# Bidirectional state-space layer followed by softmax self-attention with residual

A Trainium2 kernel in raw Bass, and a series of changes to it. Each change is traced through the code, then its result is given.

The kernel first runs `prepare` and `layer0`, which work through 32 tiles of 512 tokens and leave keys, queries, values and a residual in DRAM. `layer1` then takes 32 chunks of 512 queries, each against the 32 key blocks of its image. The tensor engine forms scores in `ps_s`, the scalar engine exponentiates them into `ph` and `probs`, gpsimd forms the low part `pl`, and the tensor engine accumulates the values in `ps_o`. The vector engine computes the row maxima of the next chunk, adds the probabilities in `ps_a`, and finishes the previous chunk through `ps_t`, which serves in turn the column sums, the transposed outputs and the negated row maxima. Within `layer1` the engines are ordered by counting semaphores, several of which are raised at the start so that the first waits pass.

## The inputs

The reference program's inputs, by name, type and shape:

~~~text
x: float32 [4, 64, 64, 256]
L0_conv_norm_g: float32 [256]
L0_conv_norm_b: float32 [256]
L0_conv_in_proj_W: float32 [256, 768]
L0_conv_fwd_xproj_W: float32 [384, 64]
L0_conv_fwd_dt_W: float32 [48, 384]
L0_conv_fwd_dt_b: float32 [384]
L0_conv_fwd_A_log: float32 [384, 8]
L0_conv_fwd_D: float32 [384]
L0_conv_bwd_xproj_W: float32 [384, 64]
L0_conv_bwd_dt_W: float32 [48, 384]
L0_conv_bwd_dt_b: float32 [384]
L0_conv_bwd_A_log: float32 [384, 8]
L0_conv_bwd_D: float32 [384]
L0_conv_dw_kernel: float32 [3, 3, 1, 384]
L0_conv_pw_W: float32 [384, 384]
L0_conv_gate: float32 [384]
L0_conv_out_W: float32 [384, 256]
L0_conv_norm2_g: float32 [256]
L0_conv_norm2_b: float32 [256]
L0_conv_fuse_W1: float32 [256, 512]
L0_conv_fuse_b1: float32 [512]
L0_conv_fuse_W2: float32 [512, 256]
L0_conv_fuse_b2: float32 [256]
L1_conv_Wf: float32 [256, 32]
L1_conv_bf: float32 [32]
L1_conv_Wg: float32 [256, 32]
L1_conv_bg: float32 [32]
L1_conv_Wh: float32 [256, 256]
L1_conv_bh: float32 [256]
L1_conv_Wo: float32 [256, 256]
L1_conv_bo: float32 [256]
L1_conv_gamma: float32 [1]
~~~

## The kernel

This version passes the check below. Parts that the changes do not touch are left out, as marked.

~~~python
from contextlib import ExitStack
import concourse.bass as bass
from concourse import mybir
ALU = mybir.AluOpType
ACT = mybir.ActivationFunctionType
AX = mybir.AxisListType
F32 = mybir.dt.float32
F32R = mybir.dt.float32r
P = 128
B, H, W, C = 4, 64, 64, 256
INNER = 384
STATES = 8
RANK = 48
CK = C // 8
EPS = 1e-5
KB = C // P
CB = INNER // P
TOK = 512
TILES = B * H * W // TOK
PER_IMAGE = H * W // TOK
ROWS = TOK // W
T = 4
SPLIT = 3 * CK
PE_ORDER = """
# ... lines 25 to 28 left out
ACT_ORDER = """
# ... lines 30 to 34 left out
DVE_ORDER = """
# ... lines 36 to 40 left out
POOL_ORDER = """
# ... lines 42 to 45 left out
RATES_BEFORE = "proj"
CHAINS = 2 * STATES
STATE_BANK_BEFORE = {0: 12 - CHAINS, 1: 15 - CHAINS, 2: 14 - CHAINS, 15: 13}
PIECES = 3
RING = 4
QUARTERS = 4
CONV_PARTS = ["conv2a", "conv0b", "conv2c"]
# ... lines 53 to 60 left out
NEXT_JOBS, OWN_JOBS, FRONT_JOBS = (jobs(True, at, False) for at in ((1,), (0,), (0, 1)))
BACK_JOBS = jobs(False, (-1,), False)
FRONT_BANKS, BACK_BANKS, STATE_BANKS = 3, 2, 3
BY_DVE = ("yt", "out", "w2", "fg", "v")
FIRST_HALF = ["p1", "s1", "y1", "p2"]
SECOND_HALF = ["s2", "y2", "z3"]
BANK_OF = {step: (i % FRONT_BANKS if i < len(FRONT_JOBS) - len(FRONT_JOBS) % FRONT_BANKS else 1)
# ... lines 68 to 80 left out
TILE_LIST = [op for q in range(CHAINS) for op in slot_ops(q)]
TILE_OPS = len(TILE_LIST)
# ... lines 83 to 86 left out
def exact(k):
    return isinstance(k, int)
# ... lines 89 to 131 left out
def layer0(nc, keep, x, w, f_d, g_d, v_d, xres_d):
    ctx = ExitStack()
    with ctx:
        def sb(name, shape, dt=F32):
            return ctx.enter_context(nc.sbuf_tensor(name, shape, dt))
        def sem(name):
            return ctx.enter_context(nc.semaphore(name))
# ... lines 139 to 206 left out
        psF = [ctx.enter_context(nc.psum_tensor(f"psF{i}", [P, 512], F32)) for i in range(FRONT_BANKS)]
        psB = [ctx.enter_context(nc.psum_tensor(f"psB{i}", [P, 512], F32)) for i in range(BACK_BANKS)]
        psS = [ctx.enter_context(nc.psum_tensor(f"psS{i}", [P, 512], F32)) for i in range(STATE_BANKS)]
# ... lines 210 to 268 left out
        def _(sp):
            load_back(sp, 0)
            def body(k, par, part):
                g = k - 1
                if part in ("all", "front", "noback") and not (exact(k) and k + 2 > TILES - 1):
                    sp.wait_ge(front_full, front_job(k + 1, "xnth"))
                    load_front(sp, k + 2)
                if part in ("all", "tail", "back"):
                    sp.wait_ge(back_dve, emptied(g, "w21")[1])
                    sp.dma_start(xres_d[g], xb[:, :, :]).then_inc(res_stored, 16)
                    sp.wait_ge(back_dve, emptied(g, "fg0")[1])
                    for dst, r0, parts in ((f_d, 0, (fg_hi, fg_hi, fg_lo)), (g_d, CK, (fg_hi, fg_lo, fg_hi))):
                        for i, src in enumerate(parts):
                            sp.dma_start(dst[g, i * CK:(i + 1) * CK, :],
                                         src[r0:r0 + CK, :].bitcast(F32)).then_inc(fg_stored, 16)
                    if not exact(g) or g < TILES - 1:
                        sp.wait_ge(res_stored, 16 * (g + 1))
                        sp.wait_ge(back_full, back_job(g, "x1t1"))
                        load_back(sp, g + 1)
                    for i in range(2):
                        sp.wait_ge(back_dve, emptied(g, f"v{i}")[1])
                        sp.dma_start(v_d[g, :, 2 * i:2 * i + 2, :], v_st[:, i, :, :].bitcast(F32)).then_inc(v_stored, 16)
            iterations(body)
            sp.wait_ge(res_stored, 16 * TILES)
            sp.wait_ge(fg_stored, 96 * TILES)
            sp.wait_ge(v_stored, 32 * TILES)
        @block.tensor
        def _(pe):
# ... lines 297 to 386 left out
            def back(step, g, par):
# ... lines 388 to 454 left out
                mm.then_inc(back_full, 1)
            def body(k, par, part):
                for step, tile, at in steps(PE_ORDER, k, part):
                    if is_back(step):
                        back(step, tile, 1 - par)
                    else:
                        front(step, tile, 1 - par if at == 1 else par)
            iterations(body)
        @block.scalar
        def _(act):
# ... lines 465 to 579 left out
            def own_terms(k, par):
# ... lines 581 to 584 left out
                for t in (0, T - 1):
                    nc.scalar.activation(y_tok[:, par, t, :], u[:, 0, t, :], ACT.Copy,
                                         scale=direct[:, par, t // (T - 1), 0, :]).then_inc(own_ok, 1)
            def body(k, par, part):
                for step, tile, at in steps(ACT_ORDER, k, part):
                    if exact(k) and k == -1 and step == RATES_BEFORE:
                        turn_rates()
                    if step.startswith("exp"):
                        decays(tile, int(step[3:]))
                    elif step == "ow":
                        own_terms(tile, par)
                    elif is_back(step) or step.startswith("ln2"):
                        back(step, tile, 1 - par)
                    else:
                        front(step, tile, 1 - par if at == 1 else par)
            iterations(body)
        @block.gpsimd
        def _(pool):
            def multiply(f, step, par):
                d, t = "fb".index(step[2]), int(step[3])
                pool.wait_ge(front_out, front_job(f, "dtf3" if d == 0 else "dtb3"))
                if t == 0 and d == 0:
                    pool.wait_ge(front_out, front_job(f, "xk2"))
                if t == 0 and not (exact(f) and f == 0):
                    pool.wait_ge(state_ok, TILE_OPS * f if d == 1 else state_op(f - 1, STATES - 1, "z3"))
                nc.gpsimd.tensor_tensor(u[:, d, t, :], dt[:, par, d, t, :], x_win[:, t, :], ALU.mult).then_inc(u_mul, 1)
            def exponents(k, q, par):
                d, n = q // STATES, q % STATES
                pool.wait_ge(front_out, front_job(k, f"dt{'fb'[d]}3"))
                if not (exact(k) and k == 0 and q < RING):
                    pool.wait_ge(acc_ok, CHAINS * k + q - RING + 1)
                for j in range(1, T):
                    last = nc.gpsimd.tensor_tensor(dec[:, q % RING, j - 1, :], dt[:, par, d, token_of(d, j), :],
                                                   rates[:, d, n, :], ALU.mult)
                last.then_inc(arg_ok, 1)
            def last_step(k, q, par):
                d = q // STATES
                t = token_of(d, T - 1)
                if q == 0:
                    pool.wait_ge(own_ok, 2 * k + 2)
                if q == STATES:
                    pool.wait_ge(state_ok, TILE_OPS * k + TILE_LIST.index((1, "e1")) + 1)
                if not (exact(k) and k == 0 and q == 0):
                    pool.wait_ge(acc_ok, CHAINS * k + q)
                pool.wait_ge(state_ok, state_op(k, q, "z3"))
                nc.gpsimd.tensor_tensor(y_tok[:, par, t, :], y_tok[:, par, t, :], dec[:, q % RING, T - 2, :],
                                        ALU.add).then_inc(acc_ok, 1)
            def body(k, par, part):
                for step, tile, at in steps(POOL_ORDER, k, part):
                    if step.startswith("um"):
                        multiply(tile, step, (1 - par) if at else par)
                    elif step.startswith("arg"):
                        exponents(tile, int(step[3:]), (1 - par) if at else par)
                    elif step.startswith("acc"):
                        last_step(tile, int(step[3:]), (1 - par) if at else par)
            pool.wait_ge(rates_ok, 2)
            iterations(body)
        @block.vector
        def _(dve):
            def norm_step(what, tile, x_in, n, stats, mv, std, shift, ok, std_ok, norm_ok):
                base = 4 * tile
                if what == "stats":
# ... lines 647 to 663 left out
            def front(step, f, par):
# ... lines 665 to 668 left out
                elif step == "gd_mul":
                    dve.wait_ge(front_out, front_job(f, "bct"))
                    nc.vector.tensor_tensor(bcm[:, par, :, :, :], bc[:, par, 0:T:T - 1, :, 0:STATES],
                                            bc[:, par, 0:T:T - 1, :, STATES:2 * STATES], ALU.mult).then_inc(direct_ok, 1)
                elif step == "gd_sum":
                    dve.wait_ge(direct_ok, 2 * f + 1)
                    nc.vector.tensor_reduce(direct[:, par, :, :, :], bcm[:, par, :, :, :], AX.X,
                                            ALU.add).then_inc(direct_ok, 1)
            def back(step, g, par):
                if step.startswith("ln2"):
# ... lines 679 to 686 left out
                if step == "fg0":
                    dve.wait_ge(fg_high, g + 1)
                    nc.vector.scalar_tensor_tensor(fg_lo[0:2 * CK, :], bank[0:2 * CK, :], fg_bias[0:2 * CK, :],
                                                   fg_hi[0:2 * CK, :].bitcast(F32), ALU.add,
                                                   ALU.subtract).then_inc(back_dve, 1)
                    return
                if step.startswith("v"):
                    dve.wait_ge(v_high, 2 * g + i + 1)
                    nc.vector.tensor_tensor(v_st[:, i, :, C:2 * C], bank[:, :].rearrange("p (t c) -> p t c", t=2),
                                            v_st[:, i, :, 0:C].bitcast(F32), ALU.subtract).then_inc(back_dve, 1)
                    return
                dve.wait_ge(back_full, back_job(g, step))
                if step.startswith("yt"):
                    dve.wait_ge(front_out, front_job(g, f"z{i}"))
                    nc.vector.tensor_tensor(y_ch[:, i, :], bank[:, :], q_sb[:, i, :],
                                            ALU.mult).then_inc(back_dve, 1)
                else:
                    half = xb[:, 2 * i:2 * i + 2, :].rearrange("p t c -> p (t c)")
                    if step == "out0":
                        dve.wait_ge(xb_loaded, 16 * T * (g + 1))
                    nc.vector.tensor_tensor(half, bank[:, :], half, ALU.add).then_inc(back_dve, 1)
            def states(k, par, slot, j):
                def scalar(q, t, what):
                    at = q % STATES + (STATES if what == "c" else 0)
                    return bc[:, par, t, q // STATES, at:at + 1]
# ... lines 712 to 718 left out
                def own_term(at):
# ... lines 720 to 725 left out
                    nc.vector.scalar_tensor_tensor(y_tok[:, par, t, :], u[:, d, t, :], coef, y_tok[:, par, t, :],
                                                   ALU.mult, ALU.add).then_inc(state_ok, 1)
                for q, op in part_of_slot(slot, j):
                    kind, step = op[0], int(op[1])
# ... lines 730 to 734 left out
                    if op == "p1":
# ... lines 736 to 743 left out
                        nc.vector.scalar_tensor_tensor(s_t, u[:, d, t0, :], scalar(q, t0, "b"), s_t,
                                                       ALU.mult, ALU.mult).then_inc(state_ok, 1)
                    elif kind == "z":
                        done(q, "y2")
                        nc.vector.scalar_tensor_tensor(dec[:, q % RING, T - 2, :], s_t, scalar(q, t, "c"),
                                                       dec[:, q % RING, T - 2, :], ALU.mult,
                                                       ALU.mult).then_inc(state_ok, 1)
                    elif kind == "p":
                        done(q, "y1")
                        dve.wait_ge(exp_ok, 2 * (CHAINS * k + q) + 2)
                        nc.vector.tensor_tensor(s_t, s_t, dec[:, q % RING, step - 1, :],
                                                ALU.mult).then_inc(state_ok, 1)
                    elif kind == "s":
                        done(q, f"p{step}")
                        nc.vector.scalar_tensor_tensor(s_t, u[:, d, t, :], scalar(q, t, "b"), s_t,
                                                       ALU.mult, ALU.add).then_inc(state_ok, 1)
                    else:
                        y_t = y_tok[:, par, t, :]
                        done(q, f"s{step}")
                        if q == 0:
                            nc.vector.tensor_scalar(y_t, s_t, scalar(q, t, "c"), None, ALU.mult).then_inc(state_ok, 1)
                        else:
                            y_before(q, step)
                            nc.vector.scalar_tensor_tensor(y_t, s_t, scalar(q, t, "c"), y_t,
                                                           ALU.mult, ALU.add).then_inc(state_ok, 1)
            def finish_weights():
                parts = [(bias_row[r0:r0 + 2, 0:n], bias_raw[r0:r0 + 2, 0:n], r0)
# ... lines 771 to 795 left out
                last.then_inc(taps_ok, 1)
            def body(k, par, part):
                for step, tile, at in steps(DVE_ORDER, k, part):
                    if step.startswith("st"):
                        states(k, par, int(step[2:]) // PIECES, int(step[2:]) % PIECES)
                    elif is_back(step) or step.startswith("ln2"):
                        back(step, tile, 1 - par)
                    else:
                        front(step, tile, 1 - par if at == 1 else par)
                    if tile == 0 and step == "ln1_shift":
                        finish_weights()
            iterations(body)
FIRST_LOADS, FIRST_VECTORS = 5, 6
def prepare(nc, w, m):
    ctx = ExitStack()
    with ctx:
        def sem(name):
            return ctx.enter_context(nc.semaphore(name))
# ... lines 814 to 867 left out
        with nc.Block() as block:
            @block.sync
            def _(sp):
                for dst, src in loads[:FIRST_LOADS]:
                    sp.dma_start(dst, src).then_inc(loaded_first, 16)
                for dst, src in vectors[:FIRST_VECTORS]:
                    sp.dma_start(dst, src, allow_slow_non_contiguous=True).then_inc(loaded_first, 16)
                m["load_front"](sp, 0)
                for dst, src in loads[FIRST_LOADS:]:
                    sp.dma_start(dst, src).then_inc(loaded, 16)
                for dst, src in vectors[FIRST_VECTORS:]:
                    sp.dma_start(dst, src, allow_slow_non_contiguous=True).then_inc(loaded, 16)
                for raw, v in ((m["y_tok"], w["fwd_A_log"]), (m["u"], w["bwd_A_log"])):
                    sp.dma_start(raw[:, :, :, :].rearrange("p a t c -> p (a t c)"),
                                 v.rearrange("c n -> (c n)").partition_broadcast(P)).then_inc(m["rates_loaded"], 16)
                sp.wait_ge(loaded, 16 * n_loads)
                sp.wait_ge(loaded_first, 16 * n_first)
            @block.gpsimd
            def _(pool):
                nc.gpsimd.memset(ident[:, :], 0.0).then_inc(built, 1)
                nc.gpsimd.memset(ones[:, :], 1.0)
                nc.gpsimd.memset(m["two"][:, :].bitcast(F32), 0.0).then_inc(zeroed, 1)
                nc.gpsimd.memset(m["bias_row"][:, :].bitcast(F32), 0.0).then_inc(zeroed, 1)
                pool.wait_ge(zeroed, 2)
                nc.gpsimd.memset(m["two"][0:2, :].bitcast(F32), 1.0).then_inc(zeroed, 1)
                pool.wait_ge(zeroed, 3)
                nc.gpsimd.memset(m["two"][64:66, :].bitcast(F32), 1.0).then_inc(zeroed, 1)
                pool.wait_ge(zeroed, 4)
                nc.gpsimd.memset(m["eps"][:, :], EPS)
                nc.gpsimd.memset(m["edge"][:, :], 1.0)
                nc.gpsimd.memset(m["xp"][:, :, :, :, :], 0.0).then_inc(built, 1)
                pool.wait_ge(built, 2)
                nc.gpsimd.affine_select(out=ident[:, :], in_=ident[:, :], compare_op=ALU.not_equal, fill=1.0,
                                        base=0, pattern=[[-1, P]], channel_multiplier=1).then_inc(built, 1)
                nc.gpsimd.memset(m["edge"][:, 0:2 * TILES:2 * PER_IMAGE], 0.0)
                nc.gpsimd.memset(m["edge"][:, 2 * PER_IMAGE - 1:2 * TILES:2 * PER_IMAGE], 0.0).then_inc(built, 1)
            @block.scalar
            def _(act):
                act.wait_ge(loaded_first, 16 * n_first)
                g0, g1 = m["gate_c"][0], m["gate_c"][-1] + 1
                nc.scalar.activation(mix[:, 0, :], col[:, g0:g1], ACT.Sigmoid)
                nc.scalar.activation(mix[:, 1, :], col[:, g0:g1], ACT.Sigmoid, scale=-1.0).then_inc(act_ok, 1)
            @block.tensor
            def _(pe):
                pe.wait_ge(built, 4)
                pe.wait_ge(loaded_first, 16 * n_first)
                for jb in range(KB):
                    for cb in range(KB):
                        mm = pe.transpose(ps[0][:, (jb * KB + cb) * P:(jb * KB + cb + 1) * P],
                                          wh[:, cb, jb * P:(jb + 1) * P], ident[:, :])
                mm.then_inc(pe_ok, 1)
                pe.wait_ge(dve_ok, 1)
                for cb in range(KB):
                    for jb in range(KB):
                        mm = pe.matmul(ps[1][:, cb * C:(cb + 1) * C], wh_t[:, jb, cb * P:(cb + 1) * P], wo[:, jb, :],
                                       start=jb == 0, stop=jb == KB - 1)
                for jb in range(KB):
                    mm = pe.matmul(ps[2][:, 0:C], bh_rep[:, jb, :], wo[:, jb, :], start=jb == 0, stop=jb == KB - 1)
                mm.then_inc(pe_ok, 1)
                pe.wait_ge(split_done, 1)
                for blk in range(2 * CB):
                    for kb in range(KB):
                        mm = pe.matmul(psB[0][:, blk:blk + 1], in_raw[:, kb, blk * P:(blk + 1) * P],
                                       col[:, m["b1_c"][kb]:m["b1_c"][kb] + 1], start=kb == 0, stop=kb == KB - 1)
                for cb in range(CB):
                    for kb in range(KB):
                        at = (cb * KB + kb) * P
                        mm = pe.transpose(psD[at // TOK][:, at % TOK:at % TOK + P], in_g[:, kb, cb * P:(cb + 1) * P],
                                          ident[:, :])
                mm.then_inc(pe_ok, 1)
                pe.wait_ge(split_done, 2)
                for kb in range(KB):
                    for cb in range(CB):
                        mm = pe.matmul(psB[1][:, kb * P:(kb + 1) * P], in_gt[:, cb, kb * P:(kb + 1) * P],
                                       xproj_raw[:, cb, :], start=cb == 0, stop=cb == CB - 1)
                for cb in range(CB):
                    mm = pe.matmul(psD[2][:, 0:1], xproj_raw[:, cb, :], m["in_bias"][:, cb:cb + 1],
                                   start=cb == 0, stop=cb == CB - 1)
                mm.then_inc(pe_ok, 1)
            @block.vector
            def _(dve):
# ... lines 949 to 974 left out
                nc.vector.tensor_reduce(m["eye"][:, :], ident[:, :].rearrange("p (i c) -> p c i", i=QUARTERS), AX.X,
                                        ALU.add).then_inc(split_done_dve, 1)
                dve.wait_ge(act_ok, 1)
                nc.vector.tensor_scalar(mix[:, 0, :], mix[:, 0, :], 0.5, None, ALU.mult)
                f0, b0 = m["df_c"][0], m["db_c"][0]
                nc.vector.tensor_tensor(mix[:, 3, :], col[:, f0:f0 + CB], col[:, b0:b0 + CB], ALU.add).then_inc(dve_ok, 1)
                dve.wait_ge(dve_ok, 2)
                nc.vector.tensor_tensor(mix[:, 2, :], mix[:, 3, :], mix[:, 0, :], ALU.mult).then_inc(split_done_dve, 1)
                nc.vector.tensor_tensor(m["mixed_bias"][:, :], m["in_bias"][:, 0:CB], mix[:, 0, :], ALU.mult)
                dve.wait_ge(pe_ok, 2)
                nc.vector.tensor_copy(m["value_w"][:, :, :].rearrange("p b c -> p (b c)"), ps[1][:, :])
                dve.wait_ge(loaded, 16 * n_loads)
                nc.vector.tensor_tensor(bo_bc, bo_bc, ps[2][:, 0:C], ALU.add).then_inc(dve_ok, 1)
                dve.wait_ge(dve_ok, 3)
                nc.vector.tensor_scalar(m["res_bc"][:, :], bo_bc, m["gamma_sb"][:, 0:1], None,
                                        ALU.mult).then_inc(dve_ok, 1)
                dve.wait_ge(dve_ok, 4)
KEYS = PER_IMAGE * T
QT = TOK // P
MAX_STEPS = 26
MAX_AT = {}
for _r in range(KEYS):
    MAX_AT.setdefault(_r * MAX_STEPS // KEYS, []).append(_r)
MAX_REDUCE, MAX_SPREAD, MAX_ROWS = MAX_STEPS, MAX_STEPS + 2, MAX_STEPS + 2
AHEAD = 2
NO_IMAGE = "first"
DEPTH = 4
SUMS_AT, TURN_AT = 2, (4, 6)
RES_AT = (4, 8, 12, 16)
def layer1(nc, keep, f_d, g_d, v_d, xres_d, out):
    ctx = ExitStack()
    with ctx:
        def sb(name, shape, dt=F32):
            return ctx.enter_context(nc.sbuf_tensor(name, shape, dt))
        def ps(name):
            return ctx.enter_context(nc.psum_tensor(name, [P, 512], F32))
        def sem(name):
            return ctx.enter_context(nc.semaphore(name))
        ident, ones, gamma_sb = keep["ident"], keep["ones"], keep["gamma"]
        f_max = sb("f_max", [P, PER_IMAGE, TOK], F32R)
        f_st = sb("f_st", [P, PER_IMAGE, TOK], F32R)
        vh = sb("vh", [P, KEYS, C], F32R)
        vl = sb("vl", [P, KEYS, C], F32R)
        gq = [sb(f"gq{i}", [P, TOK], F32R) for i in range(2)]
        probs = sb("probs", [P, DEPTH, TOK])
        ph = sb("ph", [P, DEPTH, TOK], F32R)
        pl = sb("pl", [P, DEPTH, TOK], F32R)
        part_max = sb("part_max", [P, QT, PER_IMAGE])
        shift_hl = sb("shift_hl", [P, QT, P])
        res = sb("res", [P, 2, QT, C])
        sums = sb("sums", [P, TOK])
        o_ch = sb("o_ch", [P, KB, TOK])
        total = sb("total", [P, QT])
        ps_o = [ps(f"ps_o{i}") for i in range(KB)]
        ps_s = [ps(f"ps_s{i}") for i in range(2)]
        ps_m = [ps(f"ps_m{i}") for i in range(2)]
        ps_a = ps("ps_a")
        ps_t = ps("ps_t")
# ... lines 1033 to 1058 left out
        def chunks(eng, body):
            def pair(img, h, at=("mid", "mid")):
                for par in range(2):
                    body(PER_IMAGE * img + 2 * h + par, par, img, PER_IMAGE // 2 * img + h, at[par])
            final = PER_IMAGE // 2 - 1
            pair(0, 0, ("first", "mid"))
            with eng.Fori(1, final) as h:
                pair(0, h)
            pair(0, final, ("before", "turn"))
            with eng.Fori(1, B - 1) as img:
                with eng.Fori(0, final) as h:
                    pair(img, h)
                pair(img, final, ("before", "turn"))
            with eng.Fori(0, final) as h:
                pair(B - 1, h)
            pair(B - 1, final, ("late", "last"))
        block = ctx.enter_context(nc.Block())
        @block.gpsimd
        def _(pool):
            nc.gpsimd.memset(f_st[96:P, :, :].bitcast(F32), 0.0).then_inc(const_ok, 1)
            pool.wait_ge(const_ok, 1)
            nc.gpsimd.memset(shift_hl[:, :, :], 0.0).then_inc(const_ok, 1)
            pool.wait_ge(const_ok, 2)
            nc.gpsimd.memset(f_st[96:98, :, :].bitcast(F32), 1.0).then_inc(const_ok, 1)
            pool.sem_inc(pl_ok, DEPTH)
            def body(c, par, img, half, at):
                for m in range(KEYS):
                    n = KEYS * c + m
                    pool.wait_ge(probs_ok, n + 1 + AHEAD)
                    pool.wait_ge(lo_done[1], n + 1)
                    nc.gpsimd.tensor_tensor(pl[:, m % DEPTH, :], probs[:, m % DEPTH, :],
                                            ph[:, m % DEPTH, :].bitcast(F32), ALU.subtract).then_inc(pl_ok, 1)
                    if m in RES_AT:
                        qt = RES_AT.index(m)
                        pool.wait_ge(res_loaded[par], 16 * (half + 1))
                        nc.gpsimd.tensor_tensor(res[:, par, qt, :], res[:, par, qt, :], keep["res_bc"][:, :],
                                                ALU.add).then_inc(res_ok, 1)
            chunks(pool, body)
        @block.sync
        def _(sp):
            def load_keys_max(img):
                sp.dma_start(f_max[0:SPLIT, :, :].bitcast(F32),
                             f_d[bass.ds(img * PER_IMAGE, PER_IMAGE)].rearrange("j r n -> r j n")
                             ).then_inc(fmax_loaded, 16)
            def load_keys_values(img, j):
                sp.dma_start(f_st[0:SPLIT, j, :].bitcast(F32), f_d[img * PER_IMAGE + j]).then_inc(kv_loaded[j], 16)
                for part, dst in ((slice(0, C), vh[:, T * j:T * j + T, :]), (slice(C, 2 * C), vl[:, T * j:T * j + T, :])):
                    sp.dma_start(dst.bitcast(F32), v_d[img * PER_IMAGE + j, :, :, part]).then_inc(kv_loaded[j], 16)
            def load_queries(c, par):
                sp.dma_start(gq[par][0:SPLIT, :].bitcast(F32), g_d[c]).then_inc(g_loaded[par], 16)
            def load_res(c, par):
                sp.dma_start(res[:, par, :, :], xres_d[c]).then_inc(res_loaded[par], 16)
            def store(c, par):
                for t in range(T):
                    sp.dma_start(out_tok[c, t // 2, t % 2], res[:, par, t, :]).then_inc(out_stored, 16)
            load_queries(0, 0)
            for j in range(PER_IMAGE):
                sp.dma_start(f_max[0:SPLIT, j, :].bitcast(F32), f_d[j]).then_inc(part_loaded[j], 16)
            load_queries(1, 1)
            for j in range(PER_IMAGE):
                load_keys_values(0, j)
            load_res(0, 0)
            def body(c, par, img, half, at):
                if at != "first":
                    sp.wait_ge(turn_out, QT * c + QT)
                    store(c - 1, 1 - par)
                    sp.wait_ge(out_stored, 16 * T * c)
                if at != "last":
                    load_res(c + 1, 1 - par)
                if at == "before":
                    sp.wait_ge(max_full, KEYS * (c + 2))
                    load_keys_max(img + 1)
                for j in range(PER_IMAGE - 1 if at == "turn" else 0):
                    sp.wait_ge(lo_done[1], KEYS * c + T * j + T + DEPTH)
                    load_keys_values(img + 1, j)
                if at not in ("late", "last"):
                    sp.wait_ge(s_full, KEYS * c + KEYS)
                    load_queries(c + 2, par)
                if at == "turn":
                    sp.wait_ge(lo_done[1], KEYS * (c + 1) + DEPTH)
                    load_keys_values(img + 1, PER_IMAGE - 1)
            chunks(sp, body)
            c = B * PER_IMAGE - 1
            sp.wait_ge(turn_out, QT * c + 2 * QT)
            store(c, 1)
            sp.wait_ge(out_stored, 16 * T * (c + 1))
        @block.tensor
        def _(pe):
            def scores_max(c, par, half, r, keys):
                if r == 0:
                    pe.wait_ge(g_loaded[par], 16 * (half + 1))
                    if keys is not None and keys is not NO_IMAGE:
                        pe.wait_ge(fmax_loaded, 16 * keys)
                if keys is NO_IMAGE and r < PER_IMAGE:
                    pe.wait_ge(part_loaded[r], 16)
                pe.wait_ge(max_out, KEYS * c + r + 1)
                qt, kc = r // PER_IMAGE, r % PER_IMAGE
                pe.matmul(ps_m[r % 2][:, :], gq[par][0:SPLIT, qt * P:(qt + 1) * P], f_max[0:SPLIT, kc, :],
                          start=True, stop=True).then_inc(max_full, 1)
            def spread_max(c):
                pe.wait_ge(max_ok, 4 * c + 3)
                for qt in range(QT):
                    mm = pe.transpose(ps_m[0][:, qt * P:(qt + 1) * P], shift_hl[:, qt, :], ident[:, :])
                mm.then_inc(bcast_ok, 1)
            def scores(c, par, img, m):
                if m == 0:
                    pe.wait_ge(max_ok, 4 * c + 4)
                if m % T == 0:
                    pe.wait_ge(kv_loaded[m // T], 48 * (img + 1))
                pe.wait_ge(probs_ok, KEYS * c + m - 2 + 1 + AHEAD)
                pe.matmul(ps_s[m % 2][:, :], f_st[:, m // T, m % T * P:(m % T + 1) * P], gq[par][:, :],
                          start=True, stop=True).then_inc(s_full, 1)
            def values_high(c, m, cb):
                if cb == 0:
# ... lines 1173 to 1180 left out
            def values_low(c, m, cb):
                if cb == 0:
                    pe.wait_ge(pl_ok, KEYS * c + m + 1 + DEPTH)
                pe.matmul(ps_o[cb][:, :], vh[:, m, cb * P:(cb + 1) * P], pl[:, m % DEPTH, :],
                          start=False, stop=m == KEYS - 1).then_inc(lo_done[cb], 1)
            def sum_keys(c):
                pe.wait_ge(sums_out, c + 2)
                pe.wait_ge(turn_out, QT * c + QT)
                for qt in range(QT):
                    mm = pe.transpose(ps_t[:, qt * P:(qt + 1) * P], sums[:, qt * P:(qt + 1) * P], ident[:, :])
                mm.then_inc(sum_full, 1)
            def turn_half(c, half):
                if half == 0:
                    for cb in range(KB):
                        pe.wait_ge(o_out[cb], c + 2)
                    pe.wait_ge(total_ok, 3 * c + 3)
                else:
                    pe.wait_ge(turn_out, QT * c + QT // 2 + QT)
                for i in range(QT // 2):
                    qt = QT // 2 * half + i
                    for cb in range(KB):
                        at = (i * KB + cb) * P
                        mm = pe.transpose(ps_t[:, at:at + P], o_ch[:, cb, qt * P:(qt + 1) * P], ident[:, :])
                mm.then_inc(turn_full, 1)
            def finish(c, m):
# ... lines 1206 to 1209 left out
            def body(c, par, img, half, at):
                for m in range(KEYS):
                    ending = m == KEYS - 1
                    if m > 0:
                        values_high(c, m, 0)
                    if at != "first":
                        finish(c - 1, m)
                    if m + AHEAD < KEYS:
                        scores(c, par, img, m + AHEAD)
                    elif at != "last":
                        scores(c + 1, 1 - par, img + 1 if at == "turn" else img, m + AHEAD - KEYS)
                    if at != "last":
                        for r in MAX_AT.get(m, []):
                            scores_max(c + 1, 1 - par, half + par, r, img + 1 if at == "turn" else None)
                        if m == MAX_SPREAD:
                            spread_max(c + 1)
                    if m == 0:
                        values_high(c, m, 0)
                    if not ending:
                        values_high(c, m, 1)
                    for cb in range(KB):
                        if ending and cb == 1:
                            values_high(c, m, 1)
                        if m > 0:
                            values_low(c, m - 1, cb)
                        if ending:
                            values_low(c, m, cb)
            pe.sem_inc(hi_done, DEPTH)
            for cb in range(KB):
                pe.sem_inc(lo_done[cb], DEPTH)
            pe.sem_inc(turn_full, 2)
            for r in range(KEYS):
                scores_max(0, 0, 0, r, NO_IMAGE)
            spread_max(0)
            pe.wait_ge(const_ok, 3)
            for m in range(AHEAD):
                scores(0, 0, 0, m)
            chunks(pe, body)
            for m in range(TURN_AT[-1] + 1):
                finish(B * PER_IMAGE - 1, m)
        @block.scalar
        def _(act):
            act.sem_inc(probs_ok, AHEAD)
            act.sem_inc(o_out[0], 1)
            act.sem_inc(sums_out, 1)
            def take_o(c):
                act.wait_ge(lo_done[0], KEYS * c + KEYS + DEPTH)
                act.wait_ge(turn_full, 2 * c + 2)
                nc.scalar.activation(o_ch[:, 0, :], ps_o[0][:, :], ACT.Copy).then_inc(o_out[0], 1)
            def take_sums(c):
                act.wait_ge(acc_ok, KEYS * c + KEYS + DEPTH)
                if not (exact(c) and c == 0):
                    act.wait_ge(sum_full, c)
                nc.scalar.activation(sums[:, :], ps_a[:, :], ACT.Copy).then_inc(sums_out, 1)
            def body(c, par, img, half, at):
                for m in range(KEYS):
                    n = KEYS * c + m
                    if m == 1 and at != "first":
                        take_o(c - 1)
                    if m == AHEAD and at != "first":
                        take_sums(c - 1)
                    act.wait_ge(s_full, n + 1)
                    act.wait_ge(hi_done, n + 1)
                    act.wait_ge(pl_ok, n + 1)
                    nc.scalar.activation(ph[:, m % DEPTH, :], ps_s[m % 2][:, :], ACT.Exp).then_inc(ph_ok, 1)
                    act.wait_ge(acc_ok, n + 1)
                    nc.scalar.activation(probs[:, m % DEPTH, :], ps_s[m % 2][:, :], ACT.Exp).then_inc(probs_ok, 1)
            chunks(act, body)
            take_o(B * PER_IMAGE - 1)
            take_sums(B * PER_IMAGE - 1)
        @block.vector
        def _(dve):
            def reduce_max(c, r):
                dve.wait_ge(max_full, KEYS * c + r + 1)
                qt, kc = r // PER_IMAGE, r % PER_IMAGE
                nc.vector.tensor_reduce(part_max[:, qt, kc:kc + 1], ps_m[r % 2][:, :], AX.X, ALU.max).then_inc(max_out, 1)
            def shift_parts(c):
                row, hi, lo = ps_t[:, 0:QT], shift_hl[:, :, 96], shift_hl[:, :, 97]
                dve.wait_ge(max_out, KEYS * (c + 1) + 2)
                if not (exact(c) and c == 0):
                    dve.wait_ge(turn_out, QT * (c - 1) + QT)
                    dve.wait_ge(bcast_ok, c)
                nc.vector.tensor_reduce(row, part_max[:, :, :], AX.X, ALU.max, negate=True).then_inc(max_ok, 1)
                dve.wait_ge(max_ok, 4 * c + 1)
                nc.vector.tensor_copy(hi.bitcast(F32R), row).then_inc(max_ok, 1)
                dve.wait_ge(max_ok, 4 * c + 2)
                nc.vector.tensor_tensor(lo.bitcast(F32R), row, hi, ALU.subtract).then_inc(max_ok, 1)
            def shift_rows(c, par):
                dve.wait_ge(bcast_ok, c + 1)
                nc.vector.tensor_copy(gq[par][96:P, :], ps_m[0][96:P, :]).then_inc(max_ok, 1)
            def add_keys(c, m):
                n = KEYS * c + m
                dve.wait_ge(probs_ok, n + 1 + AHEAD)
                if m == 0:
                    dve.wait_ge(sums_out, c + 1)
                    nc.vector.tensor_copy(ps_a[:, :], probs[:, m % DEPTH, :]).then_inc(acc_ok, 1)
                else:
                    dve.wait_ge(acc_ok, n + DEPTH)
                    nc.vector.tensor_tensor(ps_a[:, :], probs[:, m % DEPTH, :], ps_a[:, :], ALU.add).then_inc(acc_ok, 1)
            def take_o(c):
                dve.wait_ge(lo_done[1], KEYS * c + KEYS + DEPTH)
                dve.wait_ge(turn_full, 2 * c + 2)
                nc.vector.tensor_copy(o_ch[:, 1, :], ps_o[1][:, :]).then_inc(o_out[1], 1)
            def invert(c):
                dve.wait_ge(sum_full, c + 1)
                if not (exact(c) and c == 0):
                    dve.wait_ge(turn_out, QT * c + QT)
                nc.vector.tensor_reduce(total[:, :], ps_t[:, :].rearrange("p (q k) -> p q k", q=QT), AX.X,
                                        ALU.add).then_inc(total_ok, 1)
                dve.wait_ge(total_ok, 3 * c + 1)
                nc.vector.reciprocal(ps_t[:, 0:QT], total[:, :]).then_inc(total_ok, 1)
                dve.wait_ge(total_ok, 3 * c + 2)
                nc.vector.tensor_scalar(total[:, :], ps_t[:, 0:QT], gamma_sb[:, 0:1], None, ALU.mult).then_inc(total_ok, 1)
            def write_out(c, par, half):
                dve.wait_ge(turn_full, 2 * c + half + 1 + 2)
                if half == 0:
                    dve.wait_ge(total_ok, 3 * c + 3)
                    dve.wait_ge(res_ok, QT * c + QT)
                for i in range(QT // 2):
                    qt = QT // 2 * half + i
                    nc.vector.scalar_tensor_tensor(res[:, par, qt, :], ps_t[:, i * C:(i + 1) * C], total[:, qt:qt + 1],
                                                   res[:, par, qt, :], ALU.mult, ALU.add).then_inc(turn_out, 1)
            def finish(c, m, par):
                if m == SUMS_AT:
                    invert(c)
                if m in TURN_AT:
                    write_out(c, par, TURN_AT.index(m))
            def body(c, par, img, half, at):
                if at != "first":
                    take_o(c - 1)
                for m in range(KEYS):
                    if at != "last":
                        for r in MAX_AT.get(m, []):
                            reduce_max(c + 1, r)
                    add_keys(c, m)
                    if at != "first":
                        finish(c - 1, m, 1 - par)
                    if at != "last":
                        if m == MAX_REDUCE:
                            shift_parts(c + 1)
                        if m == MAX_ROWS:
                            shift_rows(c + 1, 1 - par)
            dve.sem_inc(max_out, 2)
            dve.sem_inc(acc_ok, DEPTH)
            dve.sem_inc(o_out[1], 1)
            dve.sem_inc(turn_out, QT)
            for r in range(KEYS):
                reduce_max(0, r)
            dve.wait_ge(const_ok, 3)
            shift_parts(0)
            shift_rows(0, 0)
            chunks(dve, body)
            take_o(B * PER_IMAGE - 1)
            for m in range(TURN_AT[-1] + 1):
                finish(B * PER_IMAGE - 1, m, 1)
def exact_zero(v):
    return isinstance(v, int) and v == 0
def build(nc, x, w, out):
    f_d = nc.dram_tensor("keys_d", [TILES, SPLIT, TOK], F32, kind="Internal").ap()
    g_d = nc.dram_tensor("queries_d", [TILES, SPLIT, TOK], F32, kind="Internal").ap()
    v_d = nc.dram_tensor("values_d", [TILES, P, T, 2 * C], F32, kind="Internal").ap()
    xres_d = nc.dram_tensor("residual_d", [TILES, P, T, C], F32, kind="Internal").ap()
    with ExitStack() as ctx:
        keep = {
            "ident": ctx.enter_context(nc.sbuf_tensor("ident", [P, P], F32)),
            "ones": ctx.enter_context(nc.sbuf_tensor("ones", [P, P], F32)),
            "gamma": ctx.enter_context(nc.sbuf_tensor("gamma_sb", [P, 1], F32)),
            "res_bc": ctx.enter_context(nc.sbuf_tensor("res_bc", [P, C], F32)),
# ... lines 1378 to 1384 left out
def kernel(**inputs):
# ... lines 1386 to 1392 left out
    for short, name in names.items():
        a = _np.ascontiguousarray(inputs[name])
        arrays[f"in_{name}_dram"] = a
        args[short] = nc.dram_tensor(f"in_{name}_dram", a.shape, _mybir.dt.from_np(a.dtype), kind="ExternalInput").ap()
    out = nc.dram_tensor("out_0_dram", (B, H, W, C), F32, kind="ExternalOutput").ap()
# ... lines 1398 to 1401 left out
~~~

## The check

Each version is built for the chip and then run in the instruction-level simulator with its race detector on. The run must end, and the outputs must be finite and agree with the reference within bounds. A version can fail by a data race (a PSUM bank conflict among them), a semaphore race, a deadlock, NaN or inf, wrong values, a read of memory that it has not written, or a refusal by the build. The simulator fills memory that was never written with NaN and refuses most reads of bytes that still belong to an earlier tile.

## Change 1, to the kernel above

~~~diff
--- before.py
+++ after.py
@@ -1187,13 +1187,13 @@
                 pe.wait_ge(sums_out, c + 2)
                 pe.wait_ge(turn_out, QT * c + QT)
                 for qt in range(QT):
-                    mm = pe.transpose(ps_t[:, qt * P:(qt + 1) * P], sums[:, qt * P:(qt + 1) * P], ident[:, :])
+                    mm = pe.matmul(ps_t[:, qt:qt + 1], sums[:, qt * P:(qt + 1) * P], ones[:, 0:1], start=True, stop=True)
                 mm.then_inc(sum_full, 1)
             def turn_half(c, half):
                 if half == 0:
                     for cb in range(KB):
                         pe.wait_ge(o_out[cb], c + 2)
-                    pe.wait_ge(total_ok, 3 * c + 3)
+                    pe.wait_ge(total_ok, 2 * c + 2)
                 else:
                     pe.wait_ge(turn_out, QT * c + QT // 2 + QT)
                 for i in range(QT // 2):
@@ -1314,16 +1314,13 @@
                 dve.wait_ge(sum_full, c + 1)
                 if not (exact(c) and c == 0):
                     dve.wait_ge(turn_out, QT * c + QT)
-                nc.vector.tensor_reduce(total[:, :], ps_t[:, :].rearrange("p (q k) -> p q k", q=QT), AX.X,
-                                        ALU.add).then_inc(total_ok, 1)
-                dve.wait_ge(total_ok, 3 * c + 1)
-                nc.vector.reciprocal(ps_t[:, 0:QT], total[:, :]).then_inc(total_ok, 1)
-                dve.wait_ge(total_ok, 3 * c + 2)
-                nc.vector.tensor_scalar(total[:, :], ps_t[:, 0:QT], gamma_sb[:, 0:1], None, ALU.mult).then_inc(total_ok, 1)
+                nc.vector.reciprocal(total[:, :], ps_t[:, 0:QT]).then_inc(total_ok, 1)
+                dve.wait_ge(total_ok, 2 * c + 1)
+                nc.vector.tensor_scalar(total[:, :], total[:, :], gamma_sb[:, 0:1], None, ALU.mult).then_inc(total_ok, 1)
             def write_out(c, par, half):
                 dve.wait_ge(turn_full, 2 * c + half + 1 + 2)
                 if half == 0:
-                    dve.wait_ge(total_ok, 3 * c + 3)
+                    dve.wait_ge(total_ok, 2 * c + 2)
                     dve.wait_ge(res_ok, QT * c + QT)
                 for i in range(QT // 2):
                     qt = QT // 2 * half + i
~~~

The change makes `sum_keys` produce column sums by matmuls with `ones`, and reduces `invert` to a reciprocal and an in-place scaling of `total`, with `total_ok` counted in twos. Two things are to be checked: whether the four `start=True` matmuls into the one bank of `ps_t` keep each other's results, and whether every `total_ok` wait equals what two increments per chunk give.

Each matmul of `sum_keys` contracts the 128 partitions of a block of `sums` with `ones[:, 0:1]`, giving one column of sums, in columns 0 to 3 of `ps_t`. By the Trainium skill's page "PSUM — Partial Sum Buffer", a starting matmul clears written bits over the bank, leaves the data, and overwrites its own output. Each of the four is a complete group, so all four columns survive. `mm.then_inc(sum_full, 1)` sits on the last, matmuls complete in program order, and `invert` reads only `ps_t[:, 0:QT]` after `sum_full` reaches `c + 1`.

Chunk `c` starts with `total_ok` at `2 * c`. The `reciprocal` brings it to `2 * c + 1`, for which the in-place scaling waits; the scaling brings it to `2 * c + 2`. `turn_half` waits for that count, so the `reciprocal`, the one reader of `ps_t` in `invert`, has ended before the transposes. `write_out` waits for it as well and reads the scaled `total`. The `reciprocal` of a later chunk `c` overwrites `total` only once `turn_out` reaches `QT * c + QT`, after every `write_out` of the preceding chunk.

Verdict: it passes the check.

Result: the version passed the check.

## Change 2, on top of change 1

~~~diff
--- before.py
+++ after.py
@@ -1193,7 +1193,7 @@
                 if half == 0:
                     for cb in range(KB):
                         pe.wait_ge(o_out[cb], c + 2)
-                    pe.wait_ge(total_ok, 2 * c + 2)
+                    pe.wait_ge(total_ok, 3 * c + 3)
                 else:
                     pe.wait_ge(turn_out, QT * c + QT // 2 + QT)
                 for i in range(QT // 2):
~~~

The change sets the `total_ok` wait in the first `turn_half` of a chunk to `3 * c + 3`, while `invert` and `write_out` stay in their two-step form. Two things are to be checked: whether `total_ok` can reach that count without work that itself needs this `turn_half`, and whether `invert` has read `ps_t` before the transposes overwrite it.

In the version it starts from, `invert` raises `total_ok` twice per chunk, by the `reciprocal` and by the scaling. After `invert(0)` the count is 2, and `turn_half` of chunk 0 now waits for `3 * 0 + 3`, which is 3. The third increment belongs to `invert(1)`. On the vector engine `finish(c - 1, m, 1 - par)` runs chunk 0's `invert` at `SUMS_AT`, 2, and its `write_out` at `TURN_AT`, 4 and 6, all in the body of chunk 1; `invert(1)` comes in the body of chunk 2.

The first `write_out` of chunk 0 waits for `turn_full` at `2 * c + half + 1 + 2`, which is 3. `pe.sem_inc(turn_full, 2)` supplies 2, and the third increment is on the last transpose of that same `turn_half`. The tensor engine thus waits for `total_ok` 3 from `invert(1)`, which stands behind a `write_out` waiting for the tensor engine.

The second place holds: a count of 3 lies past the `reciprocal`'s read of `ps_t[:, 0:QT]`, so no transpose could overwrite it early. The transposes simply never start.

Verdict: it deadlocks.

Result: the version deadlocked.

~~~text
DeadlockException: Deadlock detected!
simulate(): machine quiescent with 42 timeline(s) still parked — deadlock:
  core 0 I-34190: parked on SemWait { wait: SyncWait { sync_type: semaphore, id: 168, ant_name: Some("probs_ok"), wait_mode: sem_ge_imm, wait_value: Some(41), wait_reg: None }, receive_overhead_ns: 8 }
  core 0 I-36196: parked on SemWait { wait: SyncWait { sync_type: semaphore, id: 180, ant_name: Some("turn_out"), wait_mode: sem_ge_imm, wait_value: Some(8), wait_reg: None }, receive_overhead_ns: 0 }
  core 0 I-37414: parked on DeviceAcquire { device: Engine { engine: PE, component: WAIT_STAGE }, role: OTHER, parts: DeviceParts { mask: 65535, mode: 0 } }
[cut]
~~~

## Change 3, to the kernel above

~~~diff
--- before.py
+++ after.py
@@ -1323,7 +1323,7 @@
             def write_out(c, par, half):
                 dve.wait_ge(turn_full, 2 * c + half + 1 + 2)
                 if half == 0:
-                    dve.wait_ge(total_ok, 3 * c + 3)
+                    dve.wait_ge(total_ok, 2 * c + 2)
                     dve.wait_ge(res_ok, QT * c + QT)
                 for i in range(QT // 2):
                     qt = QT // 2 * half + i
~~~

The change lowers the `total_ok` count for which `write_out` waits from `3 * c + 3` to `2 * c + 2`, while `invert` still increments it three times and `turn_half` keeps its wait. Two things are to be checked: whether the wait on `turn_full` orders `write_out` after the last write of `total`, and whether `ps_t[:, 0:QT]` stays untouched until `invert` has read it.

`turn_full` starts at 2 through `pe.sem_inc(turn_full, 2)` and gains one from each `turn_half`, two per chunk. Before chunk `c` it stands at `2 * c + 2`. `write_out` with `half == 0` waits for `2 * c + 3`, which only the last transpose of `turn_half(c, 0)` brings. That `turn_half` first passes `pe.wait_ge(total_ok, 3 * c + 3)`, the increment that fires when the final `tensor_scalar` into `total` completes. The wait on `turn_full` therefore already carries the finished `total` to `write_out`, and the lowered count `2 * c + 2` is below `3 * c + 3` for every `c`, so it is met by then.

In `invert` the `tensor_reduce` reads all of `ps_t`, the `reciprocal` writes `ps_t[:, 0:QT]`, and the `tensor_scalar` reads it. They follow one another by the waits for `3 * c + 1` and `3 * c + 2`. The transposes of `turn_half(c, 0)` into `ps_t` wait for `3 * c + 3`, past all three. The second half waits for `turn_out` at `QT * c + QT // 2 + QT`, when both reads of the first half have ended. The bank passes from engine to engine in order.

Verdict: it passes the check.

Result: the version passed the check.

## Change 4, on top of change 1

~~~diff
--- before.py
+++ after.py
@@ -995,7 +995,7 @@
 MAX_AT = {}
 for _r in range(KEYS):
     MAX_AT.setdefault(_r * MAX_STEPS // KEYS, []).append(_r)
-MAX_REDUCE, MAX_SPREAD, MAX_ROWS = MAX_STEPS, MAX_STEPS + 2, MAX_STEPS + 2
+MAX_REDUCE, MAX_DIAGONAL, MAX_SPREAD, MAX_ROWS = MAX_STEPS, MAX_STEPS + 1, MAX_STEPS + 2, MAX_STEPS + 3
 AHEAD = 2
 NO_IMAGE = "first"
 DEPTH = 4
@@ -1020,7 +1020,10 @@
         ph = sb("ph", [P, DEPTH, TOK], F32R)
         pl = sb("pl", [P, DEPTH, TOK], F32R)
         part_max = sb("part_max", [P, QT, PER_IMAGE])
-        shift_hl = sb("shift_hl", [P, QT, P])
+        row_max = sb("row_max", [P, QT])
+        diag = sb("diag", [P, QT, P])
+        max_hi = sb("max_hi", [P, TOK], F32R)
+        pick = sb("pick", [P, 1])
         res = sb("res", [P, 2, QT, C])
         sums = sb("sums", [P, TOK])
         o_ch = sb("o_ch", [P, KB, TOK])
@@ -1075,11 +1078,12 @@
         block = ctx.enter_context(nc.Block())
         @block.gpsimd
         def _(pool):
-            nc.gpsimd.memset(f_st[96:P, :, :].bitcast(F32), 0.0).then_inc(const_ok, 1)
-            pool.wait_ge(const_ok, 1)
-            nc.gpsimd.memset(shift_hl[:, :, :], 0.0).then_inc(const_ok, 1)
-            pool.wait_ge(const_ok, 2)
-            nc.gpsimd.memset(f_st[96:98, :, :].bitcast(F32), 1.0).then_inc(const_ok, 1)
+            for i, (part, value) in enumerate((
+                    (f_st[96:P, :, :].bitcast(F32), 0.0), (pick[96:P, :], -1.0), (f_st[96:98, :, :].bitcast(F32), 1.0),
+                    (pick[96:97, :], 0.0))):
+                if i:
+                    pool.wait_ge(const_ok, i)
+                nc.gpsimd.memset(part, value).then_inc(const_ok, 1)
             pool.sem_inc(pl_ok, DEPTH)
             def body(c, par, img, half, at):
                 for m in range(KEYS):
@@ -1156,9 +1160,9 @@
                 pe.matmul(ps_m[r % 2][:, :], gq[par][0:SPLIT, qt * P:(qt + 1) * P], f_max[0:SPLIT, kc, :],
                           start=True, stop=True).then_inc(max_full, 1)
             def spread_max(c):
-                pe.wait_ge(max_ok, 4 * c + 3)
+                pe.wait_ge(max_ok, 4 * c + 2)
                 for qt in range(QT):
-                    mm = pe.transpose(ps_m[0][:, qt * P:(qt + 1) * P], shift_hl[:, qt, :], ident[:, :])
+                    mm = pe.matmul(ps_m[0][:, qt * P:(qt + 1) * P], ones[:, :], diag[:, qt, :], start=True, stop=True)
                 mm.then_inc(bcast_ok, 1)
             def scores(c, par, img, m):
                 if m == 0:
@@ -1241,7 +1245,7 @@
             for r in range(KEYS):
                 scores_max(0, 0, 0, r, NO_IMAGE)
             spread_max(0)
-            pe.wait_ge(const_ok, 3)
+            pe.wait_ge(const_ok, 4)
             for m in range(AHEAD):
                 scores(0, 0, 0, m)
             chunks(pe, body)
@@ -1283,20 +1287,23 @@
                 dve.wait_ge(max_full, KEYS * c + r + 1)
                 qt, kc = r // PER_IMAGE, r % PER_IMAGE
                 nc.vector.tensor_reduce(part_max[:, qt, kc:kc + 1], ps_m[r % 2][:, :], AX.X, ALU.max).then_inc(max_out, 1)
-            def shift_parts(c):
-                row, hi, lo = ps_t[:, 0:QT], shift_hl[:, :, 96], shift_hl[:, :, 97]
-                dve.wait_ge(max_out, KEYS * (c + 1) + 2)
-                if not (exact(c) and c == 0):
-                    dve.wait_ge(turn_out, QT * (c - 1) + QT)
-                    dve.wait_ge(bcast_ok, c)
-                nc.vector.tensor_reduce(row, part_max[:, :, :], AX.X, ALU.max, negate=True).then_inc(max_ok, 1)
-                dve.wait_ge(max_ok, 4 * c + 1)
-                nc.vector.tensor_copy(hi.bitcast(F32R), row).then_inc(max_ok, 1)
-                dve.wait_ge(max_ok, 4 * c + 2)
-                nc.vector.tensor_tensor(lo.bitcast(F32R), row, hi, ALU.subtract).then_inc(max_ok, 1)
-            def shift_rows(c, par):
-                dve.wait_ge(bcast_ok, c + 1)
-                nc.vector.tensor_copy(gq[par][96:P, :], ps_m[0][96:P, :]).then_inc(max_ok, 1)
+            def finish_max(c, what, par):
+                if what == 0:
+                    dve.wait_ge(max_out, KEYS * (c + 1) + 2)
+                    nc.vector.tensor_reduce(row_max[:, :], part_max[:, :, :], AX.X, ALU.max).then_inc(max_ok, 1)
+                elif what == 1:
+                    dve.wait_ge(max_ok, 4 * c + 1)
+                    for qt in range(QT):
+                        last = nc.vector.tensor_scalar(diag[:, qt, :], ident[:, :], row_max[:, qt:qt + 1], -1.0,
+                                                       ALU.mult, ALU.mult)
+                    last.then_inc(max_ok, 1)
+                elif what == 2:
+                    dve.wait_ge(bcast_ok, c + 1)
+                    nc.vector.tensor_copy(max_hi[96:P, :], ps_m[0][96:P, :]).then_inc(max_ok, 1)
+                else:
+                    dve.wait_ge(max_ok, 4 * c + 3)
+                    nc.vector.scalar_tensor_tensor(gq[par][96:P, :], max_hi[96:P, :].bitcast(F32), pick[96:P, :],
+                                                   ps_m[0][96:P, :], ALU.mult, ALU.add).then_inc(max_ok, 1)
             def add_keys(c, m):
                 n = KEYS * c + m
                 dve.wait_ge(probs_ok, n + 1 + AHEAD)
@@ -1343,18 +1350,21 @@
                         finish(c - 1, m, 1 - par)
                     if at != "last":
                         if m == MAX_REDUCE:
-                            shift_parts(c + 1)
+                            finish_max(c + 1, 0, 1 - par)
+                        if m == MAX_DIAGONAL:
+                            finish_max(c + 1, 1, 1 - par)
                         if m == MAX_ROWS:
-                            shift_rows(c + 1, 1 - par)
+                            finish_max(c + 1, 2, 1 - par)
+                            finish_max(c + 1, 3, 1 - par)
             dve.sem_inc(max_out, 2)
             dve.sem_inc(acc_ok, DEPTH)
             dve.sem_inc(o_out[1], 1)
             dve.sem_inc(turn_out, QT)
             for r in range(KEYS):
                 reduce_max(0, r)
-            dve.wait_ge(const_ok, 3)
-            shift_parts(0)
-            shift_rows(0, 0)
+            dve.wait_ge(const_ok, 4)
+            for what in range(4):
+                finish_max(0, what, 0)
             chunks(dve, body)
             take_o(B * PER_IMAGE - 1)
             for m in range(TURN_AT[-1] + 1):
~~~

The change spreads the negated row maxima through `ones` times `diag` instead of transposing `shift_hl`, and splits them into high and low rows of `gq` with `max_hi` and `pick`. Two things are to be checked: whether rows 96 and 97 of `gq` together carry the full shift, and whether `max_ok` and `bcast_ok` protect `diag` and `ps_m[0]` until their last reads.

`pick` is set to -1.0 in rows 96 to 127 and then to 0.0 in row 96; four memsets raise `const_ok` to 4, for which the vector engine waits. `diag` holds the negated maxima on its diagonals, so `ones` times `diag` repeats them in every row of `ps_m[0]`. `max_hi` takes their F32R copy. The last step forms `max_hi` times `pick` plus `ps_m[0]`: row 96 becomes the F32R copy, row 97 the remainder. `f_st` is 1.0 in rows 96 and 97 and 0.0 from 98 on, so from these rows `scores` adds both parts and nothing else.

`finish_max` raises `max_ok` four times per chunk. `spread_max` waits for `4 * c + 2`, the finished `diag`, itself behind all 32 `reduce_max` reads through `max_out`. Before the vector engine rewrites `diag`, its step 2 has waited for `bcast_ok` at `c + 1`, raised by the last matmul that reads it. Steps 2 and 3 read `ps_m[0]`. The tensor engine's next `scores_max` into it follows `scores` with `m == 0`, which waits for `4 * c + 4`, the end of step 3.

Verdict: it passes the check.

Result: the version passed the check.
